# A change to a kernel

A Trainium2 kernel in raw Bass. Each change is traced through the code before it is run; then its result is given, and at the end why.

## The inputs

From the reference program:

~~~python
kernel_name = 'mk_decoder_postln_d2_seqx_r8_db8e00'
~~~

The reference program's inputs, by name, type and shape:

~~~text
x: float32 [8, 256, 128]
ctx_1024: float32 [8, 256, 128]
mask_Bx1xSxS2_if1: int32 [8, 1, 256, 256]
L0_attn_Wq: float32 [128, 128]
L0_attn_Wk: float32 [128, 128]
L0_attn_Wv: float32 [128, 128]
L0_attn_Wo: float32 [128, 128]
L0_ffn_w_router: float32 [128]
L0_ffn_W_qkv: float32 [384, 128]
L0_ffn_W_out: float32 [128, 128]
L0_ffn_g1: float32 [128]
L0_ffn_g2: float32 [128]
L0_ffn_W1: float32 [341, 128]
L0_ffn_W2: float32 [341, 128]
L0_ffn_W3: float32 [128, 341]
L1_attn_wq: float32 [128, 128]
L1_attn_bq: float32 [128]
L1_attn_wk: float32 [128, 128]
L1_attn_bk: float32 [128]
L1_attn_wv: float32 [128, 128]
L1_attn_bv: float32 [128]
L1_attn_wo: float32 [128, 128]
L1_attn_bo: float32 [128]
L1_attn_wfq: float32 [128, 128]
L1_attn_bfq: float32 [128]
L1_attn_wfg: float32 [128, 128]
L1_attn_bfg: float32 [128]
L1_attn_up: float32 [16, 1, 8]
L1_attn_uz: float32 [16, 1, 8]
L1_xattn_Wv: float32 [128, 128]
L1_xattn_Wk: float32 [128, 128]
L1_xattn_Wq: float32 [128, 128]
L1_xattn_Wo: float32 [128, 128]
L1_xattn_bo: float32 [128]
L1_ffn_router_w: float32 [8, 128]
L1_ffn_router_b: float32 [8]
L1_ffn_gate_w: float32 [8, 512, 128]
L1_ffn_up_w: float32 [8, 512, 128]
L1_ffn_down_w: float32 [8, 128, 512]
~~~

## The kernel

This version passes the check below. Parts that the changes do not touch are left out, as marked.

~~~python
from contextlib import ExitStack
import numpy as np
import concourse.bass as bass
from concourse import mybir
F32 = mybir.dt.float32
BF16 = mybir.dt.bfloat16
I32 = mybir.dt.int32
U32 = mybir.dt.uint32
ALU = mybir.AluOpType
ACT = mybir.ActivationFunctionType
AX_X = mybir.AxisListType.X
P = 128
D = 128
H = 16
DH = D // H
B = 8
S = 256
T = B * S
# ... lines 19 to 26 left out
MROW = 62
# ... lines 28 to 30 left out
PVW = 32
NPARTS = 4
SEL = 64
F0 = 341
EX = 8
FE = 512
class Batch:
    def __init__(self, c, i=None):
        self.no = c if i is None else 2 * i + c
        self.par = c % 2
        self.use = c // 2 if i is None else i + c // 2
        self.first = c if i is None else None
class Signal:
    def __init__(self, sem, base):
        self.sem, self.base = sem, base
    def at(self, n):
        return self.sem, self.base + n
# ... lines 48 to 60 left out
class Split:
# ... lines 62 to 93 left out
    def tensor_steps(self, pe, ready):
        g, nc = self.g, self.g.nc
        per = len(self.jobs) // self.nchunks
        for c in range(self.nchunks):
            ready(c)
            for j in self.jobs[c * per:(c + 1) * per]:
                if j["kind"] == "sbuf":
                    continue
# ... lines 102 to 126 left out
    def scalar_steps(self, act, ready=None):
        g, nc = self.g, self.g.nc
        per = len(self.jobs) // self.nchunks
        def first_part(n):
# ... lines 131 to 144 left out
            elif j["kind"] == "keep":
                act.wait_ge(*self.projected.at(j["n_pe"] + 1))
                nc.scalar.activation(j["keep"], g.bank[self.bank(j)][:, :], ACT.Identity,
                                     bias=j["bias"]).then_inc(self.kept.sem, 1)
                act.wait_ge(*self.kept.at(j["n_keep"] + 1))
                src = j["keep"]
            if j["kind"] == "psum" and j.get("bias") is not None:
                nc.scalar.activation(s1, src, ACT.Identity, bias=j["bias"]).then_inc(self.s1_ready.sem, 1)
# ... lines 153 to 172 left out
    def vector_steps(self, dve):
# ... lines 174 to 187 left out
        def remainder(n):
# ... lines 189 to 197 left out
            if j["kind"] == "psum" and j.get("bias") is not None:
                ins = nc.vector.scalar_tensor_tensor(g.rbuf[n % 2][:, :], src, j["bias"], s1, ALU.add, ALU.subtract)
# ... lines 200 to 209 left out
    def gpsimd(self, pool):
        g, nc = self.g, self.g.nc
        for n in range(len(self.jobs) + 1):
            if n < len(self.jobs) and self.jobs[n]["kind"] == "rope":
# ... lines 214 to 216 left out
                nc.gpsimd.tensor_tensor(g.fbuf[n % 2][:, :], self.turn(n, 0), self.turn(n, 1), ALU.add)\
# ... lines 218 to 222 left out
    def sync(self, sp, first_loads=None):
        g = self.g
        per = len(self.jobs) // self.nchunks
        for n, j in enumerate(self.jobs):
# ... lines 227 to 229 left out
            rows = j["to"].rearrange("b (r d) h t -> b (d h) r t", d=DH)
            sp.wait_ge(*self.s3_ready.at(n + 1))
            w = CH // batches
            for i in range(batches):
                sp.dma_start(rows[c * batches + i], s[:, :, i * w:(i + 1) * w]).then_inc(self.written[n % NPARTS].sem, 16)
# ... lines 235 to 246 left out
        bank = g.line.ring(pe, (self, "v", c), self.v_ready.at(c + 1))
# ... lines 248 to 251 left out
    def copy_values(self, act, c):
        act.wait_ge(*self.v_projected.at(c + 1))
        bank = self.g.line.ring_bank[self, "v", c]
        self.g.nc.scalar.copy(self.values[2][:, c * TC:(c + 1) * TC, :], bank[:, :].rearrange("p (t d) -> p t d", t=TC))\
            .then_inc(self.v_ready.sem, 1)
    def rotate(self, dve, n):
# ... lines 258 to 260 left out
        for i, table in enumerate((g.cos, g.sin)):
            dve.wait_ge(*self.projected.at(2 * n + i + 1))
            nc.vector.tensor_tensor(self.turn(n, i).rearrange("p (b s) -> p b s", s=S),
                                    g.line.ring_bank[self, n, i][:, :].rearrange("p (b s) -> p b s", s=S),
                                    table[:, :].unsqueeze(1).to_broadcast([P, CH // S, S]), ALU.mult)\
              .then_inc(self.turned.sem, 1)
    def add_turns(self, pool, n):
# ... lines 268 to 271 left out
        nc.gpsimd.tensor_tensor(g.fbuf[n % 2][:, :], self.turn(n, 0), self.turn(n, 1), ALU.add).then_inc(self.rotated.sem, 1)
# ... lines 273 to 276 left out
        sem, before = self.written[n % NPARTS].at(self.writes(n - 1, n % NPARTS))
# ... lines 278 to 307 left out
    sem, value = signal.at(n)
    if value > 0:
        eng.wait_ge(sem, value)
class Item:
    def __init__(self, core, no, k):
        self.core, self.no, self.k = core, no, k
        self.par = k % 2
        self.buf, self.use = k % NBUF, k // NBUF
class Core:
    def __init__(self, g, nb, nqt, causal=False, bias=None, extra=None, xrows=0):
        self.g, self.nb, self.nqt, self.bias, self.extra, self.xrows = g, nb, nqt, bias, extra, xrows
        self.causal = causal
        self.queries = [(0, nqt * P)] + ([(P, P)] if causal else [(0, nqt * P)]) * (nqt - 1)
        self.offset = [0, nqt * P][:nqt]
        self.width = sum(n for _, n in self.queries)
        self.mx_blocks = 3 if causal else nqt
        self.values, self.value_row = None, None
        self.items = g.line.add(self)
    def rows_written(self, sp, no, which):
        pass
    def values_ready(self, pool, no):
        pass
    def loads(self, no):
        return 12 + (2 if self.xrows else 0) + (2 if self.extra is not None and no < NBUF else 0)
    def bias_for(self, b, transposed):
        g = self.g
# ... lines 334 to 339 stand in the diff
            return bank[:, 0:3 * P].rearrange("p (n k) -> p n k", k=P)[:, 0:3:2, :]
        return bank[:, 0:self.nqt * w]
    def contexts(self, no):
        return self.g.line.cx_done.at(self.items[no].cx + self.nqt)
    def values_read(self):
        return self.g.line.pv_done.at(4 * self.items[-1].k + 4)
    def maxima_read(self):
        return self.g.line.mx_done.at(H * self.items[-1].k + H)
class Line:
    LAG = 10
    TAIL = 21
    def __init__(self, g):
        self.g, self.items = g, []
        sem = lambda name: g.sem(f"core_{name}")
        self.st_ready, self.exp_done = sem("st_ready"), sem("exp_done")
        self.mx_ready, self.mx_done = sem("mx_ready"), sem("mx_done")
# ... lines 356 to 364 left out
        self.ring_units, self.ring_read, self.ring_bank = 0, [None, None], {}
# ... lines 366 to 370 left out
    def ring(self, pe, unit, read):
# ... lines 372 to 376 left out
        self.ring_bank[unit] = self.g.bank[4 + n]
        return self.g.bank[4 + n]
    def add(self, core):
        items = []
        for no in range(core.nb):
            b = Item(core, no, len(self.items))
            self.feat_total[b.buf] += 16 * core.loads(no)
            b.feat, b.cx, b.joins = self.feat_total[b.buf], self.cx_total, self.joins
            self.cx_total += core.nqt
# ... lines 386 to 392 left out
        for step in range(8 * first, 8 * end + self.TAIL):
# ... lines 394 to 398 left out
    def turns_of(self, items, step):
        k, n = divmod(step - self.LAG - 14, 8)
        b = self.item(items, k)
        qt, half = {0: (0, 0), 1: (0, 1), 3: (1, 0), 4: (1, 1)}.get(n, (2, 0))
        return (b, qt, half) if b and qt < b.core.nqt else (None, 0, 0)
    def maxima_of(self, items, step):
        k, n = divmod(step - 2, 8)
        return (self.item(items, k - 1), 1) if n == 0 else (self.item(items, k), 0) if n == 4 else (None, 0)
    def tensor(self, pe, items, side=None):
        g, nc = self.g, self.g.nc
        def maxima(b, bank, u, a, qt, start):
            core, rows = b.core, slice(64 * a, 64 * a + MROW)
# ... lines 411 to 417 stand in the diff
            return nc.tensor.matmul(g.bank[2 * (v % 2) + a][:, core.offset[kt]:core.offset[kt] + n],
                                    g.K6[b.buf][rows, v, kt * P:(kt + 1) * P], g.Q6[b.buf][rows, v, lo:lo + n],
                                    start=start, stop=core.bias is None)
        def add_bias(b, bank, transposed):
            core = b.core
            bias = core.bias_for(b, transposed)[:, 0:P if core.causal else core.nqt * core.nqt * P]
            if core.causal:
                bias = bias.unsqueeze(1).to_broadcast([P, 2, P])
            return nc.tensor.matmul(core.biased(bank), g.ident_bf[:, :], bias, start=False, stop=True)
        def phase(step, bm, be, a):
            u, v = step % 8, (step - self.LAG) % 8
            if bm:
# ... lines 430 to 439 stand in the diff
            if bm:
                mx.then_inc(self.mx_ready.sem, 1)
            if be and a == 1:
                st.then_inc(self.st_ready.sem, 1)
        def turn_m(b, half):
            pe.wait_ge(*self.mb_ready.at(2 * b.k + half + 1))
            self.bank7(pe, self.mts_done.at(2 * b.k + half + 1))
            for qt in range(b.core.nqt):
                last = nc.tensor.transpose(g.aux_bf[0:16, qt * P:(qt + 1) * P], g.MB[half][:, qt, :], g.ident_bf[:, :])
            last.then_inc(self.mt_ready.sem, 1)
        def values(n, kt):
            b, grp = self.group(items, n), n % 4
            if not b or kt >= b.core.nqt:
# ... lines 453 to 460 left out
            for hh in range(4):
                last = nc.tensor.matmul(
                    g.bank[6][PVW * hh:PVW * hh + PVW, lo:lo + w],
                    g.VA[b.par][:, kt, 8 * (hh % 2) + 2 * grp + hh // 2, :],
                    g.PT[grp % 2][:, hh, core.offset[kt]:core.offset[kt] + w],
                    start=kt == 0, stop=kt == core.nqt - 1)
            if kt == core.nqt - 1:
                last.then_inc(self.pv_done.sem, 1)
        def turn_context(b, qt, half):
            if half == 0:
                pe.wait_ge(*self.ot_done.at(4 * b.k + 4))
                self.bank7(pe, self.cx_done.at(b.cx + qt + 1))
            for grp in (2 * half, 2 * half + 1):
                last = nc.tensor.transpose(g.bank[7][:, grp * P:(grp + 1) * P], g.OT[b.par][:, grp, qt * P:(qt + 1) * P],
# ... lines 475 to 477 left out
        for step, bm, be in self.steps(items):
            if bm and step % 8 == 0:
                pe.wait_ge(*self.feat[bm.buf].at(bm.feat))
            if be:
                v = step - self.LAG
                if v % 4 == 0:
                    pe.wait_ge(*self.m_in[be.buf][v % 8 // 4].at((be.use + 1) * 32))
                after(pe, self.exp_done, v - 1)
            phase(step, bm, be, 0)
            grp, kt = divmod(step - self.LAG - 3, 2)
            values(grp, kt)
            phase(step, bm, be, 1)
# ... lines 490 to 492 left out
            b, qt, half = self.turns_of(items, step)
            if b:
                turn_context(b, qt, half)
            if side:
                side(step)
    def scalar(self, act, items, side=None):
        g, nc = self.g, self.g.nc
        def evacuate(n):
# ... lines 501 to 506 left out
            w = b.core.nqt * P
            nc.scalar.copy(g.OT[b.par][:, grp, 0:w], g.bank[6][:, 0:w]).then_inc(self.ot_done.sem, 1)
# ... lines 509 to 515 left out
        def m_rows(b, half):
            act.wait_ge(*self.mt_ready.at(2 * b.k + half + 1))
            if b.k >= 1:
                before = self.items[b.k - 1]
                act.wait_ge(*self.m_in[before.buf][half].at((before.use + 1) * 32))
            w = b.core.nqt * P
            nc.scalar.copy(g.MT[half][:, 0:w], g.aux_bf[0:16, 0:w]).then_inc(self.mts_done.sem, 1)
        for step, bm, be in self.steps(items):
# ... lines 524 to 531 left out
            if side:
                side(step)
    def vector(self, dve, items, side=None):
        g, nc = self.g, self.g.nc
        def maxima(b, step):
            u = step % 8
            if u % 4 == 0:
                after(dve, self.mb_ready, 2 * b.k + u // 4 - 1)
# ... lines 540 to 545 stand in the diff
            four = slice(4 * half, 4 * half + 4)
            dve.wait_ge(*self.mx_done.at(H * b.k + 8 * half + 8))
            nc.vector.tensor_tensor(g.MS[:, 1, :, four], g.MS[:, 1, :, four], g.MS[:, 2, :, four], ALU.min)\
              .then_inc(self.joined.sem, 1)
        def context(b, qt):
            dve.wait_ge(*self.cxt_ready.at(b.cx + qt + 1))
            sums = g.bank[7][:, :].rearrange("p (u a w) -> p u a w", a=2, w=PVW)
            rsum = g.rsum[:, :].rearrange("p (u a) -> p u a", a=2)
            nc.vector.reciprocal(rsum, sums[:, :, :, DH]).then_inc(self.chain.sem, 1)
            dve.wait_ge(*self.chain.at(b.cx + qt + 1))
            nc.vector.tensor_tensor(g.CX[:, b.no * b.core.nqt + qt, :].rearrange("p (d a u) -> p u a d", d=DH, a=2),
                                    sums[:, :, :, 0:DH], rsum.unsqueeze(3).to_broadcast([P, H // 2, 2, DH]), ALU.mult)\
              .then_inc(self.cx_done.sem, 1)
        for step, bm, be in self.steps(items):
            if bm:
                maxima(bm, step)
                if bm.core.causal and step % 4 == 3:
                    join(bm, step % 8 // 4)
            b, qt, half = self.turns_of(items, step)
            if b and half == 1:
                context(b, qt)
            if side:
                side(step)
    def gpsimd(self, pool, items, side=None):
# ... lines 570 to 572 left out
        def value_rows(b):
            nqt, bias = b.core.nqt, b.core.value_row
            after(pool, self.pv_done, 4 * b.k - 4)
            b.core.values_ready(pool, b.no)
            to = g.VA[b.par][:, 0:nqt, :, 0:DH]
            v = b.core.values[:, b.no * nqt:(b.no + 1) * nqt, :].rearrange("p t (d h) -> p t h d", d=DH)
            if bias is None:
                nc.gpsimd.tensor_copy(to, v).then_inc(self.va_ready.sem, 1)
            else:
                row = bias.rearrange("p (d h) -> p h d", d=DH)
                for n in range(nqt):
                    last = nc.gpsimd.tensor_tensor(to[:, n, :, :], v[:, n, :, :], row, ALU.add)
                last.then_inc(self.va_ready.sem, 1)
        def parts_of_m(b, half):
            four = slice(4 * half, 4 * half + 4)
            if b.core.causal:
                pool.wait_ge(*self.joined.at(b.joins + half + 1))
            else:
                pool.wait_ge(*self.mx_done.at(H * b.k + 8 * half + 8))
            after(pool, self.mt_ready, 2 * b.k + half - 1)
            m = g.MS[:, 0:b.core.nqt, :, four]
            parts = g.MB[half][:, 0:b.core.nqt, :].rearrange("p q (a w u) -> p q a w u", a=2, w=2)
# ... lines 595 to 597 left out
        for step, bm, be in self.steps(items):
            k, n = divmod(step, 8)
            if bm and n == 4:
                parts_of_m(bm, 0)
            if bm and n == 5:
                value_rows(bm)
# ... lines 604 to 607 left out
    def load(self, sp, b, which="qkx"):
        g, core = self.g, b.core
        w = core.nqt * P
        after(sp, self.st_ready, 8 * (b.k - NBUF + 1))
        for n, src in zip("qkx", core.rows):
            if n not in which:
                continue
            core.rows_written(sp, b.no, n)
            to = (g.K6 if n == "k" else g.Q6)[b.buf]
            for a in range(2):
                heads = src[b.no, :, 8 * a:8 * a + 8, :]
                for first, lo, k in {"q": [(0, 0, 3 * DH), (3 * DH, 0, 2 * DH), (5 * DH, 0, DH)],
                                     "k": [(0, 0, 3 * DH), (3 * DH, DH, 2 * DH), (5 * DH, 2 * DH, DH)],
                                     "x": [(XROW, 0, core.xrows)]}[n]:
                    sp.dma_start(to[64 * a + first:64 * a + first + k, :, 0:w], heads[lo:lo + k])\
                      .then_inc(self.feat[b.buf].sem, 16)
                if n == "q" and core.extra is not None and b.no < NBUF:
                    sp.dma_start(to[64 * a + XROW:64 * a + MROW, :, :], core.extra[a]).then_inc(self.feat[b.buf].sem, 16)
    def first_loads(self, sp, items, which="qkx"):
        for b in items[0:2]:
            self.load(sp, b, which)
    def sync(self, sp, items, side=None):
        g = self.g
        def m_rows(b, half):
            w = b.core.nqt * P
            sp.wait_ge(*self.mts_done.at(2 * b.k + half + 1))
            for a in range(2):
                sp.dma_start(g.Q6[b.buf][64 * a + MROW:64 * a + MROW + 2, 4 * half:4 * half + 4, 0:w],
                             g.MT[half][8 * a:8 * a + 8, 0:w]).then_inc(self.m_in[b.buf][half].sem, 16)
        for step, bm, be in self.steps(items):
# ... lines 638 to 647 left out
def rsqrt(g, t, out, v, scratch, n):
    nc = g.nc
    out, v, sq = out[:, 0:n], v[:, 0:n], scratch[:, 0:n]
    t.done(nc.vector.tensor_scalar(out.bitcast(I32), v.bitcast(I32), -0.5, float(0x5F3759DF), ALU.mult, ALU.add))
    for _ in range(3):
        t.done(nc.vector.scalar_tensor_tensor(sq, out, -0.5, out, ALU.mult, ALU.mult))
        t.done(nc.vector.tensor_tensor(sq, sq, v, ALU.mult))
        t.done(nc.vector.scalar_tensor_tensor(out, sq, 1.5, out, ALU.add, ALU.mult))
def moments(g, t, tiles, rstd):
# ... lines 657 to 659 left out
        last = nc.vector.bn_stats(g.stats[:, i, :], tiles[i])
    t.done(last)
    for i in range(n):
        last = nc.vector.bn_aggr(g.meanvar[:, i, :], g.stats[:, i, :])
    t.done(last)
    t.done(nc.vector.tensor_scalar(g.var[:, 0:n], g.meanvar[:, 0:n, 1], EPS, None, ALU.add))
# ... lines 666 to 669 left out
        last = g.nc.vector.tensor_scalar(out[:, i, :], y[:, i, :], g.meanvar[:, i, 0:1], g.rstd[:, i:i + 1],
                                         ALU.subtract, ALU.mult)
    return last
MOMENTS_CHAIN = 3 + 10
class Post:
# ... lines 675 to 678 left out
    def __init__(self, g, name, core, w=None, bias=False, scatter=None, add=None, logits=None, streamed=False):
        self.streamed, self.alone = streamed, 1 if streamed else 2
        self.g, self.w, self.core, self.scatter, self.logits = g, w, core, scatter, logits
# ... lines 682 to 684 left out
        if add:
            self.add = add
        n = NC if w is not None else 0
# ... lines 688 to 697 left out
        self.bias = bias
        self.tally = None
        self.Y = [y[:, :].rearrange("p (t d) -> p t d", t=TC) for y in (*g.turn, *g.fbuf)]
    def run(self, kind, eng, place, between=iter(())):
        if place != "after":
            place -= 8 * self.core.items[-1].k + 8
        pieces = {"T": self.turn, "C": self.copy, "P": self.project, "A": self.add,
                  "M": self.take_moments, "N": self.norm, "R": self.turn_x,
                  "Q": self.copy_x, "S": self.scatter, "G": self.logits}
        for piece in self.places.get(place, "").split():
            if piece == "I":
                next(between, None)
            elif piece[0] in self.WHERE[kind] and not (piece[0] in "TCP" and self.w is None or
# ... lines 711 to 714 left out
    def add_bias(self, pool, bias):
        g, nc = self.g, self.g.nc
        for c in range(NC):
            x = g.X[:, c * TC:(c + 1) * TC, :]
            last = nc.gpsimd.tensor_tensor(x, x, bias.unsqueeze(1).to_broadcast([P, TC, D]), ALU.add)
# ... lines 720 to 749 left out
    def add(self, dve, c):
        g, nc = self.g, self.g.nc
        if self.bias and c == 0:
            dve.wait_ge(*self.biased.at(1))
        if self.w is not None:
            dve.wait_ge(*self.projected.at(c + 1))
            bank = g.line.ring_bank[self, c] if self.streamed else g.bank[5]
# ... lines 757 to 760 left out
        nc.vector.tensor_tensor(self.Y[c], more, g.X[:, c * TC:(c + 1) * TC, :], ALU.add).then_inc(self.added.sem, 1)
    def take_moments(self, dve, k):
# ... lines 763 to 766 left out
        n = slice(chunks[0] % 2 * TC, chunks[-1] % 2 * TC + TC)
        scale, offset = g.scale[chunks[0] // 2][:, n], g.offset[chunks[0] // 2][:, n]
        moments(g, t, [self.Y[c][:, i, :] for c in chunks for i in range(TC)], scale)
        nc.vector.scalar_tensor_tensor(offset, g.meanvar[:, 0:TC * self.alone, 0], -1.0, scale, ALU.mult, ALU.mult)\
          .then_inc(self.moments.sem, 1)
    def norm(self, act, c):
        g, nc = self.g, self.g.nc
        act.wait_ge(*self.moments.at(c // self.alone + 1))
        for i in range(TC):
            n = c % 2 * TC + i
            last = nc.scalar.activation(g.X[:, c * TC + i, :], self.Y[c][:, i, :], ACT.Identity,
                                        scale=g.scale[c // 2][:, n:n + 1], bias=g.offset[c // 2][:, n:n + 1])
# ... lines 779 to 795 left out
class Depths:
    NP = B // 2
    FC = [(0, P), (P, P), (2 * P, F0 - 2 * P)]
    def __init__(self, g, name):
# ... lines 800 to 823 left out
        self.post = Post(g, name, None, scatter=self.scatter, add=self.add)
# ... lines 825 to 829 left out
        free = [buf[:, :, :].rearrange("p a b -> p (a b)") for buf in g.PT]
# ... lines 831 to 835 left out
        self.HN = sb("HN", [P, self.NP, D])
# ... lines 837 to 840 left out
    def select_tensor(self, pe, ready, keys):
# ... lines 842 to 846 left out
        keys.tensor(pe, lambda c: None)
        pe.wait_ge(*self.ranked.at(1))
        pe.wait_ge(*keys.v_ready.at(NC))
        pe.wait_ge(*keys.r1_ready.at(NC))
# ... lines 851 to 864 left out
        for p in range(self.NP):
            last = nc.tensor.transpose(g.bank[5][:, p * P:(p + 1) * P], self.HN[:, p, :], g.ident[:, :])
# ... lines 867 to 878 left out
    def rms(self, t, x, out):
# ... lines 880 to 884 left out
        t.done(nc.vector.tensor_scalar(g.var[:, 0:self.NP], self.ss[:, :], 1.0 / D, 1e-6, ALU.mult, ALU.add))
# ... lines 886 to 889 left out
    def select_vector(self, dve, keys):
        g, nc = self.g, self.g.nc
        t = self.t = Tally(dve, self.chain)
        self.junk2 = g.Y
# ... lines 894 to 896 left out
        row = lambda n: g.bank[n // TC][:, n % TC // 2 * S:(n % TC // 2 + 1) * S]
# ... lines 898 to 903 left out
        for n in range(NT):
            last = nc.vector.tensor_scalar(junk(n), row(n), self.scol[:, n:n + 1], None, ALU.is_gt, ALU.add,
                                           accum_out=self.above[:, n:n + 1])
        t.done(last)
        steps = keys.vector_steps(dve)
# ... lines 909 to 917 left out
        t.done(nc.vector.tensor_tensor(self.rank[:, :], self.above[:, :], self.ties[:, :], ALU.add))
# ... lines 919 to 924 left out
        self.rms(t, self.XS, self.HN).then_inc(self.hidden.sem, 1)
    def feed_tensor(self, pe, ready, between):
# ... lines 927 to 937 left out
        for p in range(self.NP):
            last = nc.tensor.transpose(g.bank[7][:, p * P:(p + 1) * P], self.HN[:, p, :], g.ident[:, :])
# ... lines 940 to 954 left out
    def scatter(self, pe, c):
# ... lines 956 to 960 left out
        for half in range(2):
            rows = slice(SEL * half, SEL * half + SEL)
            for k in range(2):
                last = nc.tensor.matmul(self.bank_of(c, half)[:, k * P:(k + 1) * P], self.GT[rows, c, k, :],
                                        self.X1[rows, c, :], start=True, stop=True)
# ... lines 966 to 968 left out
    def add(self, dve, c):
        g, nc = self.g, self.g.nc
        dve.wait_ge(*self.scattered.at(c + 1))
        for half in range(2):
            two = slice(2 * half, 2 * half + 2)
            last = nc.vector.scalar_tensor_tensor(self.post.Y[c][:, two, :], g.X[:, c * TC + 2 * half:c * TC + 2 * half + 2, :],
                                                  2.0, self.bank_of(c, half)[:, 0:2 * P].rearrange("p (n d) -> p n d", d=D),
                                                  ALU.mult, ALU.add)
# ... lines 977 to 987 left out
    def feed_vector(self, dve, between):
# ... lines 989 to 993 left out
        t.done(nc.vector.tensor_tensor(self.X1[:, :, :], self.XA[:, :, :], self.XS[:, :, :], ALU.add))
        self.rms(t, self.X1, self.HN).then_inc(self.h2.sem, 1)
        for n, (lo, w) in enumerate(self.FC):
            dve.wait_ge(*self.tanh.at(n + 1))
            t.done(nc.vector.scalar_tensor_tensor(self.TH[0:w, n, :], self.TH[0:w, n, :], 1.0, g.bank[2 * n][0:w, :],
                                                  ALU.add, ALU.mult))
# ... lines 1000 to 1002 left out
        nc.vector.tensor_tensor(self.X1[:, :, :], tiles(g.bank[6]), self.XA[:, :, :], ALU.add).then_inc(self.delta.sem, 1)
        self.post.run("vector", dve, "after", between)
class Gauss:
    def __init__(self, g, name):
# ... lines 1007 to 1009 left out
        self.bias = g.sem(f"{name}_bias")
# ... lines 1011 to 1033 left out
    def tensor(self, pe):
# ... lines 1035 to 1037 left out
        def c_in(c):
            if c == 1:
                pe.wait_ge(*self.bias.at(1))
# ... lines 1041 to 1061 left out
    def scalar(self, act):
        g, nc = self.g, self.g.nc
        for c in range(NC):
            act.wait_ge(*self.c_in.at(c + 1))
            act.wait_ge(*self.bias.at(1))
            if c >= 2:
                act.wait_ge(*self.pz.at(c - 1))
            for k in range(2):
                b = 2 * c + k
                last = nc.scalar.activation(self.C[:, c % 2, k * S:(k + 1) * S], g.bank[6 - c % 2][:, k * S:(k + 1) * S], ACT.Tanh,
                                            bias=self.cbias[:, b:b + 1])
# ... lines 1073 to 1081 left out
    def sums(self, dve, c, kept):
# ... lines 1083 to 1087 left out
    def vector(self, dve):
# ... lines 1089 to 1091 left out
        t.done(nc.vector.tensor_scalar(self.cbias[:, :], g.bank[5][:, 0:B], 1.0 / S, g.col("a1_bfq"), ALU.mult, ALU.add))
        nc.vector.tensor_scalar(self.cbias[:, :], self.cbias[:, :], g.col("a1_bfg"), None, ALU.add).then_inc(self.bias.sem, 1)
        dve.wait_ge(*self.acted.at(1))
        ab, a, b = self.AB, self.AB[:, 0, :, :], self.AB[:, 1, :, :]
        t.done(nc.vector.tensor_scalar(self.ez[:, :, :], self.ez[:, :, :], 1.0, None, ALU.add))
# ... lines 1097 to 1111 left out
    def sync(self, sp, rows):
        sp.wait_ge(*self.copied.at(2))
        for first, part in ((0, 0), (3, 0), (6, 1)):
            sp.dma_start(rows.rearrange("b r h t -> (r h) b t")[first * H:(first + 3) * H],
                         self.AR[3 * H * part:3 * H * part + 3 * H, :].rearrange("p (b t) -> p b t", b=B)).then_inc(self.written.sem, 16)
class Mask:
# ... lines 1118 to 1120 left out
        self.bank = {}
# ... lines 1122 to 1134 left out
    def turn(self, pe, i, bank):
        g, nc = self.g, self.g.nc
        pe.wait_ge(*self.made.at(2 * i + 2))
        self.bank[i] = bank.bitcast(BF16)
        for n in range(8):
            b, kt, qt = 2 * i + n // 4, n // 2 % 2, n % 2
            last = nc.tensor.transpose(self.bank[i][:, n * P:(n + 1) * P],
                                       g.mask_q[:, b * 2 * S + qt * S + kt * P:b * 2 * S + qt * S + kt * P + P],
# ... lines 1143 to 1148 left out
class Router:
    NH = NT // 2
# ... lines 1151 to 1168 left out
        half, first = divmod(c, NC // 2)
# ... lines 1170 to 1183 left out
    def vector(self, dve, half):
# ... lines 1185 to 1189 left out
        rows = lambda ap: ap.unsqueeze(1).to_broadcast([P, self.NH, EX])
        L, W1, W2, d, first, second = (self.half(ap, half) for ap in (self.L, self.W1, self.W2, self.d, self.first, self.second))
        dve.wait_ge(*self.logits.at(half + 1))
        t.done(nc.vector.tensor_tensor(L, self.bank(half), rows(g.router_b[:, :]), ALU.add))
        for m, out in ((self.half(self.m1, half), first), (self.half(self.m2, half), second)):
            t.done(nc.vector.reduce_max(m, L, axis=AX_X))
            t.done(nc.vector.tensor_tensor(W1, L, wide(m), ALU.is_equal))
            t.done(nc.vector.tensor_tensor(W1, W1, rows(g.descending[:, :]), ALU.mult))
            t.done(nc.vector.reduce_max(d, W1, axis=AX_X))
            t.done(nc.vector.tensor_tensor(out, W1, wide(d), ALU.is_equal))
            if out is first:
                t.done(nc.vector.tensor_scalar(W2, first, -1e30, None, ALU.mult))
                t.done(nc.vector.tensor_tensor(L, L, W2, ALU.add))
        nc.vector.tensor_tensor(d, self.half(self.m2, half), self.half(self.m1, half), ALU.subtract).then_inc(self.gap.sem, 1)
    def weigh(self, dve):
        nc, t = self.g.nc, self.tally
        dve.wait_ge(*self.gap_exp.at(1))
        t.done(nc.vector.tensor_scalar(self.m1[:, :], self.d[:, :], 1.0, None, ALU.add))
# ... lines 1208 to 1210 left out
class Experts:
    HB = T // P - 1 + EX
    BLOCKS = 2 * HB
    FT = FE // P
    def __init__(self, g, router, xs, ys):
# ... lines 1216 to 1234 left out
        self.y_ready = g.sem("experts_y_ready")
        self.y_out = [g.sem(f"experts_y_out{i}") for i in range(2)]
# ... lines 1237 to 1243 left out
        self.row = sb("experts_row", [P, 2, NT], U32)
# ... lines 1245 to 1247 left out
        self.before = sb("experts_before", [P, EX, EX])
        self.until = sb("experts_until", [P, EX])
        self.shift = sb("experts_shift", [P, EX])
        self.passed = sb("experts_passed", [1, self.HB, EX])
        self.lookup = sb("experts_lookup", [1, self.BLOCKS])
        self.lookup_int = sb("experts_lookup_int", [1, self.BLOCKS], I32)
        self.w12 = g.BIG[:, 0:2 * EX * FE].rearrange("p (a e f) -> p a e f", a=2, e=EX)
        self.w3 = g.BIG[:, 2 * EX * FE:3 * EX * FE].rearrange("p (e n d) -> p e n d", e=EX, n=self.FT)
        self.xb = [g.OT[0][:, i, 0:D] for i in range(2)]
        self.xt = [g.OT[1][:, i, 0:P] for i in range(2)]
        self.hid = g.rbuf
# ... lines 1259 to 1264 stand in the diff
            first, tiles = n * NT, min(NT, self.BLOCKS - n * NT)
            eng.dma_start(self.xs[first * P:(first + tiles) * P, :].rearrange("(p t) d -> p t d", p=P),
                          g.CTX[:, 0:tiles, :]).then_inc(self.filled.sem, 16)
    def place_tensor(self, pe, half):
        g, nc, n_half = self.g, self.g.nc, self.router.NH
        both = self.router.half(self.both, half)
        pe.wait_ge(*self.chosen.at(half + 1))
        bank = g.bank[1][:, 0:n_half * EX].rearrange("p (n e) -> p n e", e=EX)
# ... lines 1273 to 1279 left out
    def place_vector(self, dve, half):
# ... lines 1281 to 1286 left out
        nc.vector.tensor_tensor(both, chosen[0], chosen[1], ALU.add).then_inc(self.chosen.sem, 1)
        dve.wait_ge(*self.counted.at(half + 1))
        bank = g.bank[1][:, 0:r.NH * EX].rearrange("p (n e) -> p n e", e=EX)
# ... lines 1290 to 1297 left out
        t.done(nc.vector.tensor_scalar(self.shift[:, :], self.shift[:, :], float(P), float(half * self.HB * P),
                                       ALU.mult, ALU.add))
        t.done(nc.vector.tensor_tensor(place, bank, self.shift[:, :].unsqueeze(1).to_broadcast([P, r.NH, EX]), ALU.add))
# ... lines 1301 to 1303 left out
        mine = slice(half * r.NH, (half + 1) * r.NH)
# ... lines 1305 to 1308 left out
        nc.vector.tensor_scalar(self.result_row[:, :, mine], self.pos[:, :, mine], float(-half * self.HB * P), None, ALU.add)\
          .then_inc(self.result_rows.sem, 1)
        mine = slice(half * self.HB, (half + 1) * self.HB)
        t.done(nc.vector.tensor_tensor(self.passed[:, :, :], self.until[0:1, :].unsqueeze(1).to_broadcast([1, self.HB, EX]),
                                       g.iota[0:1, 0:self.HB].unsqueeze(2).to_broadcast([1, self.HB, EX]), ALU.is_le))
        t.done(nc.vector.reduce_sum(self.lookup[:, mine], self.passed[:, :, :], axis=AX_X))
        t.done(nc.vector.tensor_scalar(self.lookup[:, mine], self.lookup[:, mine], float(EX - 1), None, ALU.min))
        nc.vector.tensor_copy(self.lookup_int[:, mine], self.lookup[:, mine]).then_inc(self.table.sem, 1)
    def scatter(self, pool, normed):
        g, nc = self.g, self.g.nc
        pool.wait_ge(*self.filled.at(16 * self.FILLS))
# ... lines 1320 to 1325 stand in the diff
                                                 g.X[:, n, :], None).then_inc(self.scattered[half].sem, 16)
    LOOPS = ((0, (HB - 4) // 4), ((HB - 4) // 4 + 2, (BLOCKS - 4) // 4))
    def steps(self, eng, body, second_half=None):
        def part(js, i):
            for j in js:
                body(j, i)
        done = 0
        for half, (first, end) in enumerate(self.LOOPS):
# ... lines 1334 to 1341 left out
    def half_of(self, b):
        return self.loop_half if b.first is None else int(b.no >= self.HB)
    def block(self, j, i):
        return None if j < 0 or j >= self.BLOCKS else Batch(j, i)
    def used(self, b, times):
        return b.first is None or b.first >= times
# ... lines 1348 to 1354 left out
    def sync(self, sp, out):
        def load(b):
            sp.dma_start(self.xb[b.par], block_of(self.xs, b.no)).then_inc(self.x_in[b.par].sem, 16)
# ... lines 1358 to 1362 left out
        def step(j, i):
            if self.block(j + 2, i) and (i is not None or j + 2 < self.BLOCKS):
                sp.wait_ge(*self.turned.at(Batch(j, i).no + 1))
                load(Batch(j + 2, i))
            if j >= 1:
                b = Batch(j - 1, i)
                sp.wait_ge(*self.y_ready.at(b.no + 1))
                half = self.half_of(b)
                sp.dma_start(block_of(self.ys[half], b.no - half * self.HB), self.yb[b.par])\
                  .then_inc(self.y_out[b.par].sem, 16)
# ... lines 1373 to 1380 left out
    def tensor(self, pe):
        g, nc = self.g, self.g.nc
        def turn_x(b):
            pe.wait_ge(*self.x_in[b.par].at((b.use + 1) * 16))
            if self.used(b, 1):
                pe.wait_ge(*self.xt_ready.at(b.no))
            nc.tensor.transpose(g.bank[7][:, 0:P], self.xb[b.par], g.ident[:, :]).then_inc(self.turned.sem, 1)
        def gate_or_up(b, a):
            for f in range(self.FT):
                last = nc.tensor.matmul(g.bank[2 * a + b.par][:, f * P:(f + 1) * P],
                                        self.wb[b.par][:, a, f * P:(f + 1) * P],
                                        self.xt[b.par], start=True, stop=True)
            last.then_inc((self.up if a else self.gate).sem, 1)
        def down(b, e):
            pe.wait_ge(*self.mixed.at(b.no + 1))
            if self.used(b, 1):
                pe.wait_ge(*self.y_ready.at(b.no))
            for f in range(self.FT):
                last = nc.tensor.matmul(g.bank[6][:, 0:D], self.hid[b.par][:, f * P:(f + 1) * P],
# ... lines 1400 to 1425 left out
    def scalar(self, act):
        g, nc = self.g, self.g.nc
        def copy_weights(b):
            if self.used(b, 2):
                act.wait_ge(*self.up.at(b.no - 1))
            nc.scalar.copy(self.wb[b.par], self.w12[:, :, bass.ds(self.expert(nc.scalar, b), 1), :]
                           .rearrange("p a e f -> p a (e f)"))
        def copy_x(b):
            act.wait_ge(*self.turned.at(b.no + 1))
            nc.scalar.copy(self.xt[b.par], g.bank[7][:, 0:P]).then_inc(self.xt_ready.sem, 1)
        def step(j, i):
# ... lines 1437 to 1439 left out
            if b:
# ... lines 1441 to 1443 left out
                nc.scalar.activation(g.fbuf[b.par][:, :], g.bank[b.par], ACT.Tanh, scale=0.5).then_inc(self.tanh.sem, 1)
# ... lines 1445 to 1453 left out
    def vector(self, dve):
        g, nc, r, t = self.g, self.g.nc, self.router, self.t
        def step(j, i):
            b, before = self.block(j, i), self.block(j - 1, i)
            if b:
# ... lines 1459 to 1461 left out
                nc.vector.scalar_tensor_tensor(g.turn[b.par][:, :], g.fbuf[b.par][:, :], 1.0, g.bank[b.par],
                                               ALU.add, ALU.mult).then_inc(self.halved.sem, 1)
            if b:
# ... lines 1465 to 1468 left out
                nc.vector.scalar_tensor_tensor(self.hid[b.par][:, :], g.turn[b.par][:, :], 0.5, g.bank[2 + b.par],
                                               ALU.mult, ALU.mult).then_inc(self.mixed.sem, 1)
            if before:
                dve.wait_ge(*self.down.at(before.no + 1))
                if self.used(before, 2):
                    dve.wait_ge(*self.y_out[before.par].at(before.use * 16))
                nc.vector.tensor_copy(self.yb[before.par], g.bank[6][:, 0:D]).then_inc(self.y_ready.sem, 1)
        self.steps(dve, step)
        dve.wait_ge(*r.routed.at(1))
        for c in range(NC):
            dve.wait_ge(*self.gathered[c].at(16 * 2 * TC))
            x = g.X[:, c * TC:(c + 1) * TC, :]
            for k, y in enumerate((g.V, g.CX)):
                for n in range(c * TC, (c + 1) * TC):
                    last = nc.vector.scalar_tensor_tensor(g.X[:, n, :], y[:, n, :], r.gate[:, k, n:n + 1], g.X[:, n, :],
                                                          ALU.mult, ALU.add)
                t.done(last)
            layernorm(g, t, x, x).then_inc(self.normed.sem, 1)
    def gather(self, pool):
# ... lines 1488 to 1495 stand in the diff
                                                 bass.IndirectOffsetOnAxis(ap=self.result_row[:, k, n:n + 1], axis=0))\
                      .then_inc(self.gathered[n // TC].sem, 16)
WEIGHTS = ["a0_qa", "a0_qb", "a0_ka", "a0_kb", "a0_v", "a0_o",
           "a1_q", "a1_k", "a1_v", "a1_o", "a1_fq", "a1_fg",
           "x1_q", "x1_k", "x1_v", "x1_o", "f0_q", "f0_k", "f0_v", "f0_o"]
COLUMNS = ["a1_bq", "a1_bk", "a1_bfq", "a1_bfg", "f0_g1", "f0_g2"]
ROWVECS = ["a1_bv", "a1_bo", "x1_bo"]
class Globals:
# ... lines 1504 to 1511 left out
        sem, base = self.shared[name]
        self.shared[name][1] += total
        return Signal(sem, base)
    def sb(self, name, shape, dt=F32):
        return self.ctx.enter_context(self.nc.sbuf_tensor(name, shape, dt))
    def allocate(self):
# ... lines 1518 to 1530 left out
        self.Q6, self.K6 = six[:NBUF], six[NBUF:]
# ... lines 1532 to 1535 left out
        self.MS = sb("MS", [P, 3, 2, H // 2])
# ... lines 1537 to 1543 left out
        self.Y = sb("Y", [P, TC, D])
# ... lines 1545 to 1561 left out
        self.bank = [PS[:, i, :] for i in range(8)]
# ... lines 1563 to 1588 left out
def program(nc, io, out):
    with ExitStack() as ctx:
        g = Globals(nc, ctx, io)
        g.allocate()
        sem = g.sem
# ... lines 1594 to 1609 left out
        for c in range(NC):
            for wa, wb, to in (("a0_qa", "a0_qb", rows_q[0]), ("a0_ka", "a0_kb", rows_k[0])):
                jobs.append(dict(kind="rope", w=[g.w(wa), g.w(wb)], src=xt[c], to=to, query=to is rows_q[0]))
# ... lines 1613 to 1618 left out
        core_x0 = Core(g, B, 2, causal=True, bias=(g.causal_q[:, :], g.causal_k[:, :]), extra=slopes)
# ... lines 1620 to 1622 left out
        depths = Depths(g, "f0")
        jobs = [dict(kind="psum", w=[g.w("f0_q")], src=depths.HT[:, :], to=rows_f[0], query=True),
                dict(kind="psum", w=[g.w("f0_k")], src=depths.HT[:, :], to=rows_f[1], query=False)]
        split_f0 = Split(g, jobs, (g.w("f0_v"), depths.HT, g.V), 1)
        core_f0 = Core(g, depths.NP, 1, bias=(g.depth_q[:, :], g.depth_k[:, :]), extra=zeros)
        gauss = Gauss(g, "ga1")
        jobs = []
        for c in range(NC):
            jobs.append(dict(kind="keep", w=[g.w("a1_q")], src=xt[c], bias=g.col("a1_bq"),
                             keep=gauss.MQ[:, c * CH:(c + 1) * CH], to=rows_q[1], query=True))
            jobs.append(dict(kind="psum", w=[g.w("a1_k")], src=xt[c], bias=g.col("a1_bk"), to=rows_k[1], query=False))
        split_a1 = Split(g, jobs, (g.w("a1_v"), g.XT, g.V), NC)
        core_a1 = Core(g, B, 2, xrows=9)
        post_a1 = Post(g, "pa1", core_a1, g.w("a1_o"), bias=True)
# ... lines 1637 to 1642 stand in the diff
        experts = Experts(g, router, dram("experts_x", (Experts.BLOCKS * P, D), F32),
                          [dram(f"experts_y{i}", (Experts.HB * P, D), F32) for i in range(2)])
        core_a0.rows, core_x0.rows = (rows_q[0], rows_k[0]), (rows_q[1], rows_k[1])
        core_f0.rows, core_x1.rows = rows_f, (rows_q[0], rows_k[2])
        core_a1.rows = (rows_q[1], rows_k[1], rows_x)
        core_a0.values = core_f0.values = core_a1.values = g.V
        core_x0.values = core_x1.values = g.CTX
# ... lines 1650 to 1658 left out
        def _(sp):
# ... lines 1660 to 1727 left out
            def first_loads():
                line.first_loads(sp, core_x1.items)
            split_x1.sync(sp, first_loads)
            split_x1.wait_written(sp)
            line.sync(sp, core_x1.items)
            sp.wait_ge(*core_x1.values_read())
# ... lines 1734 to 1736 left out
        def _(pe):
# ... lines 1738 to 1779 left out
            depths.select_tensor(pe, ready, split_x1_keys)
            def ready(c):
                pe.wait_ge(*depths.h_ready.at(1))
# ... lines 1783 to 1791 left out
            def chunk_ready(c):
                pe.wait_ge(*depths.post.added.at(NC))
                pe.wait_ge(*depths.post.xt_ready.at(c + 1))
            depths.feed_tensor(pe, ready, split_a1.tensor_steps(pe, chunk_ready))
# ... lines 1796 to 1812 left out
            line.tensor(pe, core_x1.items, lambda step: post_x1.run("tensor", pe, step))
            def ready():
                pe.wait_ge(*core_x1.contexts(-1))
                pe.wait_ge(*core_x1.maxima_read())
# ... lines 1817 to 1826 left out
        def _(act):
# ... lines 1828 to 1874 left out
            depths.select_scalar(act)
            split_f0.scalar(act)
            line.scalar(act, core_f0.items)
            depths.feed_scalar(act, split_a1.scalar_steps(act))
# ... lines 1879 to 1881 left out
            line.scalar(act, core_x1.items, lambda step: post_x1.run("scalar", act, step))
# ... lines 1883 to 1886 left out
        def _(dve):
# ... lines 1888 to 1892 left out
            def side(step):
# ... lines 1894 to 1905 left out
                for c in range(NC):
# ... lines 1907 to 1909 left out
                    if at == 39:
                        if c == 0:
                            dve.wait_ge(*x_in.at(16))
                        post_a0.add(dve, c)
# ... lines 1914 to 1923 left out
            depths.select_vector(dve, split_x1_keys)
            split_f0.vector(dve)
            line.vector(dve, core_f0.items)
            def steps():
                for c, _ in enumerate(split_a1.vector_steps(dve)):
                    gauss.sums(dve, c, split_a1.kept)
                    yield
            depths.feed_vector(dve, steps())
# ... lines 1932 to 1934 left out
            line.vector(dve, core_x1.items, lambda step: post_x1.run("vector", dve, step))
# ... lines 1936 to 1944 left out
        def _(pool):
            for buf in g.VA:
                last = nc.gpsimd.memset(buf[:, :, :, :], 0.0)
            last.then_inc(va_zeroed.sem, 1)
            pool.wait_ge(*va_zeroed.at(1))
            for buf in g.VA:
                last = nc.gpsimd.memset(buf[:, :, :, DH:DH + 1], 1.0)
# ... lines 1952 to 1988 left out
            pool.wait_ge(*depths.post.xt_turned.at(NC))
# ... lines 1990 to 1999 left out
            line.gpsimd(pool, core_x1.items)
# ... lines 2001 to 2056 left out
def layout(a):
# ... lines 2058 to 2074 left out
    rows = {"a1_bv": a["L1_attn_bv"], "a1_bo": a["L1_attn_bo"], "x1_bo": a["L1_xattn_bo"]}
    io["rowvecs"] = np.repeat(np.stack([rows[n][DFIRST] for n in ROWVECS])[None], P, axis=0)
# ... lines 2077 to 2108 left out
~~~

## The check

Each version is built for the chip and then run in the instruction-level simulator with its race detector on. The run must end, and the outputs must be finite and agree with the reference within bounds. A version can fail by a data race, a semaphore race, a deadlock, NaN or inf, wrong values, a read of memory that it has not written, or a refusal by the build. The simulator fills memory that was never written with NaN and refuses most reads of bytes that still belong to an earlier tile.

## Change 1, to the kernel above

~~~diff
--- before.py
+++ after.py
@@ -334,6 +334,8 @@
         if self.bias == "batch":
             return (g.mask_k if transposed else g.mask_q)[:, b.no * 2 * S:(b.no + 1) * 2 * S]
         return self.bias[1 if transposed else 0]
+    def matrix_bias(self, a):
+        return self.bias is not None and not (self.bias == "batch")
     def biased(self, bank):
         w = self.nqt * P
         if self.causal:
@@ -411,7 +413,7 @@
             first = P if core.causal and qt == 1 else qt * core.nqt * P
             kw = P if core.causal and qt == 0 else core.nqt * P
             return nc.tensor.matmul(bank[:, first:first + kw], g.Q6[b.buf][rows, u, qt * P:(qt + 1) * P],
-                                    g.K6[b.buf][rows, u, 0:kw], start=start, stop=core.bias is None)
+                                    g.K6[b.buf][rows, u, 0:kw], start=start, stop=not core.matrix_bias(a))
         def scores(b, v, a, kt, start):
             core, rows = b.core, slice(64 * a, 64 * a + 64)
             lo, n = core.queries[kt]
@@ -430,10 +432,10 @@
                 bank = self.ring(pe, ("mx", step, a), self.mx_done.at(2 * step + a + 1))
             for i in range(2):
                 if bm and i < bm.core.nqt:
-                    mx = maxima(bm, bank, u, a, bm.core.nqt - 1 - i, bm.core.bias is None or i == 0)
+                    mx = maxima(bm, bank, u, a, bm.core.nqt - 1 - i, not bm.core.matrix_bias(a) or i == 0)
                 if be and i < be.core.nqt:
                     st = scores(be, v, 1 - a, i, be.core.bias is None or i == 0)
-            if bm and bm.core.bias is not None:
+            if bm and bm.core.matrix_bias(a):
                 mx = add_bias(bm, bank, False)
             if be and be.core.bias is not None:
                 st = add_bias(be, g.bank[2 * (v % 2) + 1 - a], True)
@@ -540,6 +542,14 @@
             n, w = b.core.mx_blocks, P if b.core.causal else b.core.nqt * P
             for a in range(2):
                 dve.wait_ge(*self.mx_ready.at(2 * step + a + 1))
+                if b.core.bias is not None and not b.core.matrix_bias(a):
+                    for qt in range(n):
+                        keys = slice(qt * w, (qt + 1) * w)
+                        last = nc.vector.tensor_tensor_reduce(
+                            b.core.sums[a][:, 2 * qt:2 * qt + 2, :].rearrange("p n d -> p (n d)"), self.ring_bank["mx", step, a][:, keys],
+                            b.core.bias_for(b, False)[:, keys], -1.0, 3e38, ALU.add, ALU.min, g.MS[:, qt, a, u:u + 1])
+                    last.then_inc(self.mx_done.sem, 1)
+                    continue
                 nc.vector.tensor_reduce(g.MS[:, 0:n, a, u], self.ring_bank["mx", step, a][:, 0:n * w]
                                         .rearrange("p (n k) -> p n k", n=n), axis=AX_X, op=ALU.max, negate=True).then_inc(self.mx_done.sem, 1)
         def join(b, half):
@@ -1259,6 +1269,7 @@
         self.wb = [v[:, :, :, :].rearrange("p a h w -> p (a h w)").rearrange("p (a f) -> p a f", a=2) for v in g.VA]
         self.yb = [g.Y[:, i, :] for i in range(2)]
     FILLS = -(-BLOCKS // NT)
+    BEGUN = 4
     def fill(self, eng, pieces):
         g = self.g
         for n in pieces:
@@ -1320,6 +1331,8 @@
         for half in range(2):
             pool.wait_ge(*normed.at(NC // 2 * (half + 1)))
             pool.wait_ge(*self.positions.at(half + 1))
+            if half == 1:
+                pool.wait_ge(*self.y_ready.at(self.BEGUN))
             for n in range(half * NT // 2, (half + 1) * NT // 2):
                 for k in range(2):
                     nc.gpsimd.indirect_dma_start(self.xs, bass.IndirectOffsetOnAxis(ap=self.row[:, k, n:n + 1], axis=0),
@@ -1488,8 +1501,9 @@
         g, nc = self.g, self.g.nc
         for half in range(2):
             pool.wait_ge(*self.result_rows.at(half + 1))
+            done = (half + 1) * self.HB + (0 if half else self.BEGUN)
             for par in range(2):
-                pool.wait_ge(*self.y_out[par].at(16 * (((half + 1) * self.HB + 1 - par) // 2)))
+                pool.wait_ge(*self.y_out[par].at(16 * ((done + 1 - par) // 2)))
             for n in range(half * NT // 2, (half + 1) * NT // 2):
                 for k, y in enumerate((g.V, g.CX)):
                     nc.gpsimd.indirect_dma_start(y[:, n, :], None, self.ys[half],
@@ -1637,6 +1651,7 @@
         split_x1 = Split(g, [dict(kind="psum", w=[g.w("x1_q")], src=xt[c], to=rows_q[0], query=True)
                                     for c in range(NC)], None, NC)
         core_x1 = Core(g, B, 2, bias="batch", extra=zeros)
+        core_x1.sums = g.Y, depths.HN
         router = Router(g)
         post_x1 = Post(g, "px1", core_x1, g.w("x1_o"), bias=True, logits=router.chunk)
         router.stream = post_x1
~~~

### Trace

**1. The diff in order.**
- `matrix_bias(a)`: a new predicate, true only for a bias that is a pair of tables.
- `maxima` in the tensor part: `stop` now follows the predicate.
- `phase`: the `start` flag of the maxima matmuls and the guard on `add_bias(bm, bank, False)` follow it, so the bias matmul into the ring bank (4 or 5) goes away for core_x1.
- `maxima` in the vector part: two `tensor_tensor_reduce` instructions per (step, a) read a ring bank and `mask_q`, and write `sums[a]` and `MS`. One `mx_done` increment follows.
- `BEGUN = 4`. `scatter` waits `y_ready` ≥ 4 before half 1. `gather` of half 0 waits for 27 blocks instead of 23.
- `core_x1.sums = g.Y, depths.HN`.

**2. Which cores change.** For bias None (core_a0, core_a1), `matrix_bias` is False. So `stop=True`, `start=True` and no bias matmul, as before. For a tuple bias (core_x0, core_f0), a tuple compared with `"batch"` is False, so `matrix_bias` is True; `stop=False`, start only at i == 0, and `add_bias` closes the group, as before. Only core_x1 changes. The scores path still tests `be.core.bias is None`, so `mask_k` is still added there.

**3. PSUM flags for x1.** For each (step, a), i=0 writes qt=1 into columns 256..511, and i=1 writes qt=0 into columns 0..255. Both have start and stop. Does the second start damage the first? The Trainium skill's PSUM page says a first matmul clears written bits over the bank, not data. No later matmul accumulates on either half before the next start, so both halves stand. `mx` is the i=1 matmul; its `then_inc` covers i=0, because matmuls complete in program order (the TensorE page).

**4. Row tiles.** Maxima for a use rows from 64a and write the ring bank. The interleaved scores use 1-a and write `bank[2*(v%2)+1-a]`, in 0..3. Both maxima matmuls of one unit share one row tile. Reuse of a ring bank passes through the `mx_done` wait given to `self.ring`. No two row tiles meet in a bank.

**5. Vector operands.** The bank slice is `[P, 256]` fp32 in PSUM, and the mask slice is SBUF, so there is one PSUM tensor input. `sums[a][:, 2*qt:2*qt+2, :]` flattens to 2·128 = 256. qt=1 takes rows 2..3. `HN` has NP = 8//2 = 4 rows. `g.Y` has TC rows: a chunk is CH = 512 tokens (two batches of 256, as Gauss indexes `b = 2*c + k`), hence 4 tiles. The accumulator target `MS[:, qt, a, u:u+1]` is `[P,1]` fp32 in SBUF. Shapes agree.

**6. Mask columns.** `bias_for(b, False)` is columns b.no·512..+512. `Mask.turn` reads `mask_q` at b·2S + qt·S + kt·P, so qt=0 is 0..255 and qt=1 is 256..511. The keys slices are 0:256 and 256:512, and the bank puts qt at `qt * core.nqt * P` = 0 and 256. They match.

**7. The value.** The old result was −max(score+bias). The new one is a minimum of −1·(score+bias) from 3e38, which is the same number, provided the scale multiplies the sum. The skill does not say where the scale applies. The constants −1.0, 3e38 and `ALU.min` fit this reading, and fp32 is kept throughout.

**8. Is `mask_q` ready for VectorE?** It has a new reader. Before, TensorE read it in `add_bias` at step 0. PE is ordered after the mask writers by `pe.wait_ge(*self.made.at(2 * i + 2))`. VectorE waits `mx_ready` at 2·step+a+1, incremented by a later PE matmul, so the order carries over. The call site of `turn` is left out, but TensorE's old read at step 0 needed the same order. At the other end, a later overwriter waiting on `values_read` follows `mx_done` through MB, MT, m_in and exp.

**9. Scratch reuse.** Does step s+1 write `sums[a]` while step s still writes it? VectorE waits `mx_ready` for (s+1, a). PE issued that matmul after `mx_done` freed the ring bank, which was last used by (s, a) since two units alternate per step. So the previous reduce has finished. The increment sits on the qt=1 instruction, and VectorE is a strict FIFO. Scratch halves for qt=0 and qt=1 are disjoint, and nothing reads them.

**10. Other users of scratch.** `HN` is allocated under its own name; its last printed readers are PE's transposes in `feed_tensor`. Their results lead through `tanh` to VectorE's feed steps, long before core_x1. `g.Y` was `junk2` for VectorE in select, and becomes `yb` in the experts. `yb` is first written after x1: PE waits `core_x1.maxima_read()` before going on, so block 0's `down` follows every reduce. Users in omitted lines cannot be judged.

**11. Counts.** `mx_done` rises 1 per (step, a): 16 per item, as `H * b.k + 8 * half + 8` needs. For the last item k the total increase is 16, matching `maxima_read`. The `mb_ready` wait at u%4==0 still precedes the `MS` overwrite, because the new branch comes after it in the same function.

**12. Scatter wait.** HB = 16−1+8 = 23, BLOCKS = 46. Pool waits `y_ready` ≥ 4 before half 1's scatter. Can blocks 0..3 need that scatter? The scatter increments `scattered[half]` per half, and block 23 is the first of half 1; it is loaded at step 21 by `load(Batch(j + 2))`. Block 3's y needs loads up to about block 5. VectorE's `place_vector(1)` needs PE and not the scatter, by the printed lines. SP's opening waits are left out; nothing printed forms a cycle.

**13. Gather wait.** Half 0: done = 27, so par 0 waits 16·14 (even blocks 0..26) and par 1 waits 16·13 (odd 1..25). Blocks 23..26 need scatter half 1, which Pool issued before gather. No printed block step waits on `gathered`; VectorE waits on it only after `self.steps`. Half 1: done = 46, 23 each, as before. Is an intermediate count ambiguous? VectorE waits `y_out[par]` at use·16 before rewriting `yb`, so stores of one parity are never in flight together.

**14. Weighing.** No fault came out. The riskiest new access is VectorE's scratch write to `g.Y` and `HN`, with its read of `mask_q`; the ring's `mx_done` wait before `mx_ready`, and PE's `made` wait, close it. What remains is omitted users of `g.Y`, SP's omitted opening waits, and the scale's placement. The forecast is that the version passes.

Verdict before the run: it passes the check (chance of passing: 82 in 100).

### Result

The version passed the check. It also gave the right result on a Trainium2 chip.

## Why change 1 passed

A near version failed with a data race:

~~~text
RaceCondition: Single-core race (core 0)
WRITE(Y) without proper synchronization with prior op WRITE(Y) which is DVE instruction #1012, but this WRITE is only synchronized with DVE instructions through #1011.
Prior Instruction I-13122 : DVE TENSOR_TENSOR_REDUCE_ADD_MIN wait:S[core_mx_ready]>=449 out=[dt.float32@Y_set:[[512, 128], [1, 256]], dt.float32@MS_set:[[48, 128], [1, 1]]] in=[dt.float32@PS_set+2048:[[4096, 128], [1, 256]], dt.bfloat16@mask_q_set:[[4096, 128], [1, 256]], 300000000000000000000000000000000000000, -1] isa_opcode=174 verify=True op_name=TENSOR_TENSOR_REDUCE_ADD_MIN rd1_en=True subdim=0 shape=CustomDveShape.TTSS imm2=0.0 row=1 perf_max=0 stateful=False 
[cut]
~~~

From that version to this one:

~~~diff
--- before.py
+++ after.py
@@ -547,5 +547,5 @@
                         keys = slice(qt * w, (qt + 1) * w)
                         last = nc.vector.tensor_tensor_reduce(
-                            g.Y[:, 2 * qt:2 * qt + 2, :].rearrange("p n d -> p (n d)"), self.ring_bank["mx", step, a][:, keys],
+                            b.core.sums[a][:, 2 * qt:2 * qt + 2, :].rearrange("p n d -> p (n d)"), self.ring_bank["mx", step, a][:, keys],
                             b.core.bias_for(b, False)[:, keys], -1.0, 3e38, ALU.add, ALU.min, g.MS[:, qt, a, u:u + 1])
                     last.then_inc(self.mx_done.sem, 1)
@@ -1652,4 +1652,5 @@
                                     for c in range(NC)], None, NC)
         core_x1 = Core(g, B, 2, bias="batch", extra=zeros)
+        core_x1.sums = g.Y, depths.HN
         router = Router(g)
         post_x1 = Post(g, "px1", core_x1, g.w("x1_o"), bias=True, logits=router.chunk)
~~~

The riskiest access is the unread scratch output of `nc.vector.tensor_tensor_reduce`. The near version sent both values of `a` to `g.Y[:, 2 * qt:2 * qt + 2, :]`. Its prior write waits `core_mx_ready` >= 449 = 2·224 + 0 + 1. Step 224 is the first of core_x1 (8 + 8 + 4 + 8 = 28 earlier items), with `a` = 0. The input offsets, bank 4 and `mask_q` column 0, make it qt = 0.

The later write is cut from the message. The repair moves only the `a` = 1 writes off `g.Y` and the race is gone, so the later write is one of those; the first that overlaps these columns is qt = 0 of `a` = 1 in the same step. Its wait, 450, comes from a matmul in the other ring bank, and that matmul needs no `mx_done` from (224, 0). The message states the rule: the later write is synchronized only through #1011, so queue order did not cover #1012.

Here `b.core.sums[a]`, from `core_x1.sums = g.Y, depths.HN`, separates the two. The same buffer returns one step later. By then `self.ring(pe, ("mx", step, a), self.mx_done.at(2 * step + a + 1))` has registered the read mark that PE waits on before reusing that bank, so `mx_ready` carries the order. The ring's body is left out; `self.ring_read` has two entries.

The near version's scratch is never read before being rewritten, so likely no value suffers on a chip (not run).

The trace in hindsight. The forecast was right. Step 9 decided it: same-`a` reuse is ordered by the two alternating ring units, while step 5 had given the two `a` values separate four-row buffers. The trace did not name the a = 0 against a = 1 overlap that the near version hit.

No step's conclusion is shown false. Step 7's "fp32 is kept throughout" is loose: the message shows `mask_q` read as bfloat16, which VectorE converts to its fp32 arithmetic, so the argument stands. The counts hold: 16 `mx_done` per item, 23 and 46 blocks, 14 and 13 stores for 27.

Several steps rest on left-out lines: step 9 on the ring's body, step 10 on where `ready` with `core_x1.maxima_read()` is called, step 12 on SP's opening waits, step 13 on the pool's call order.

The pass settles the omitted users of `g.Y` and the opening waits. It agrees with the scale's placement but shows it only weakly, because the check sees outputs that `context` divides by their row sums, not the maxima themselves.

To carry over. When a fused reduce on VectorE also writes a full-width scratch output, check that each rewrite of that scratch is ordered by a semaphore wait or an explicit drain after the earlier write, even if nothing reads it. A ring of two banks orders only reuse of the same bank, so scratch shared by both units needs one buffer per unit, or a semaphore wait or an explicit drain between the two writes.
